# A change to a kernel

A Trainium2 kernel in raw Bass for eight cores. Each change is traced through the code before it is run; then its result is given, and at the end why.

## The kernel

This version passes the check below. Parts that the changes do not touch are left out, as marked.

~~~python
from contextlib import ExitStack
import numpy as np
import concourse.bass as bass
from concourse import mybir
F32 = mybir.dt.float32
F32R = mybir.dt.float32r
BF16 = mybir.dt.bfloat16
U32 = mybir.dt.uint32
ALU = mybir.AluOpType
ACT = mybir.ActivationFunctionType
AX = mybir.AxisListType.X
P = 128
CORES = 8
B, L, D = 1, 512, 128
T = L // P
INTER = 512
C1 = INTER // P
H = 16
G = 4
NG = H // G
LD, HD = 32, 64
HD2 = 8
# ... lines 23 to 27 left out
NEG = -1e30
ROWS = 96
UNITS = 10
PCOL = (0, 512, 1024, 896)
# ... lines 32 to 35 left out
NAT_PIECES = (((0, 3, 0),), ((0, 0, 0), (0, 2, 128)), ((1, 3, 0),), ((1, 0, 0), (1, 2, 128)),
              ((0, 1, 0), (1, 1, 256)))
MAIN_PIECES = (((0, 0, 0),), ((1, 0, 0),), ((0, 1, 0), (0, 3, 384)), ((1, 1, 0), (1, 3, 384)),
# ... lines 39 to 48 left out
        self.scale, self.inv, self.mg = scale, inv, mg
class LayerSems:
    def __init__(self, sem, i):
# ... lines 52 to 58 left out
        self.res = sem(f"l{i}_res")
# ... lines 60 to 66 left out
class AttentionSems(LayerSems):
    def __init__(self, sem, i):
        LayerSems.__init__(self, sem, i)
        self.q = sem(f"l{i}_q")
        self.qh = sem(f"l{i}_qh")
        self.ql = sem(f"l{i}_ql")
        self.nat = sem(f"l{i}_nat")
        self.mx = sem(f"l{i}_mx")
        self.ml = sem(f"l{i}_ml")
        self.mt = sem(f"l{i}_mt")
        self.mr = sem(f"l{i}_mr")
        self.main = sem(f"l{i}_main")
        self.ex = sem(f"l{i}_ex")
# ... lines 80 to 88 left out
        self.kh = sem(f"l{i}_kh")
        self.kl = sem(f"l{i}_kl")
        self.pk = sem(f"l{i}_pk")
        self.vp = sem(f"l{i}_vp")
        self.qst = [sem(f"l{i}_qst{j}") for j in range(2)] if i == 1 else None
# ... lines 94 to 106 stand in the diff
class Fp4Sems(LayerSems):
    def __init__(self, sem, i):
        LayerSems.__init__(self, sem, i)
# ... lines 110 to 135 left out
def wait(eng, sem, count):
    if count > 0:
        eng.wait_ge(sem, count)
# ... lines 139 to 141 left out
    for _ in range(times):
# ... lines 143 to 149 left out
        last = dve.bn_stats(k.stats[:, t, :], k.x[:, t, :])
# ... lines 151 to 156 left out
        last = dve.bn_aggr(k.mv[:, t, :], k.stats[:, t, :])
# ... lines 158 to 168 left out
        last = dve.tensor_scalar(k.nrm[:, t, :], k.x[:, t, :], k.mv[:, t, 0:1],
                                 k.rstd[:, t:t + 1], ALU.subtract, ALU.mult)
# ... lines 171 to 178 left out
        last = pe.transpose(bank[:, n * P:(n + 1) * P], src[:, t, :], k.ident[:, :])
    last.then_inc(s.tr, 1)
def turned(act, k, s, a, bank):
    act.wait_ge(s.tr, a + 1)
    act.activation(k.nT[:, cols_of(a)], bank[:, 0:HT * P], ACT.Copy).then_inc(s.nT, 1)
# ... lines 184 to 190 left out
        last = pe.matmul(out, k.w1[:, c * P:(c + 1) * P], k.nT[:, cols_of(a)],
                         start=True, stop=True)
# ... lines 193 to 208 left out
def mlp_bias(pool, k, s, a):
    pool.wait_ge(s.n, a + 1)
    pool.tensor_tensor(k.x[:, half_of(a), :], k.x[:, half_of(a), :],
                       k.b2[:, :].unsqueeze(1).to_broadcast([P, HT, D]), ALU.add).then_inc(s.xb, 1)
def mlp_residual(dve, k, s, a):
    dve.wait_ge(s.y, a + 1)
    dve.wait_ge(s.xb, a + 1)
    xs = k.x[:, half_of(a), :].rearrange("p t d -> p (t d)")
    dve.scalar_tensor_tensor(xs, k.bank[5 + 2 * a][:, 0:HT * P], 0.5, xs, ALU.mult, ALU.add)\
# ... lines 218 to 224 stand in the diff
    pair, u = divmod(n - PAIR_UNITS - 1, PAIR_UNITS)
    return pair if u == 0 and 0 <= pair < 2 * NG else None
def project_at(n):
    g, u = divmod(n - 4, UNITS)
    return g + 2 if u == 0 and 0 <= g < NG - 2 else None
def group_done(n, latent, after):
    g, u = divmod(n - main_lag(latent) - (UNITS - 1) - after, UNITS)
    return g if u == 0 and 0 <= g < NG else None
def steps(latent):
# ... lines 234 to 254 stand in the diff
    lag = main_lag(latent)
    spare = Spare(k)
    free = [[], []]
    def take(*readers):
        i = spare.next
        for sem, count in free[i]:
            wait(pe, sem, count)
        free[i] = readers
        return spare.take()
# ... lines 264 to 277 stand in the diff
                if g == 0:
                    pe.wait_ge(s.kl, 1)
# ... lines 280 to 295 stand in the diff
            where, what = out[:, first:first + P], mask[:, :]
        else:
            step = diagonals[1] - first
            where = out[:, :].rearrange("p (n c) -> p n c", c=P)[:, first // P::step // P, :]
            what = mask[:, :].unsqueeze(1).to_broadcast([P, 2, P])
        return pe.matmul(where, k.ident_b[:, :], what, start=False, stop=True)
    def maxima(pair):
        out = take((s.ml, pair + 1))
        g, h = divmod(2 * pair, G)
# ... lines 305 to 338 stand in the diff
            for h in range(G):
                c = PCOL[j] + (t - j) * P
                last = row_sum(g, h, t, k.probs[:, g % 2, h, c:c + P],
                               (j, t) == (KEY_ORDER[0], 0) and (latent or g % SET == 0),
                               (j, t) == (KEY_ORDER[-1], T - 1) and g % SET == SET - 1)
# ... lines 344 to 350 stand in the diff
        for t in range(1, T):
            for h in range(G):
                last = row_sum(g, h, t, k.psum[:, g % 2, h, (t - 1) * P:t * P], False,
                               (g, t) == (SET - 1, T - 1))
        if g < NG - 2:
            last.then_inc(s.den, 1)
    def values(g, j):
        if j == KEY_ORDER[0]:
            if g < NG - 1:
                wait(pe, s.yt, g)
            else:
                pe.wait_ge(s.mx, ALL_UNITS)
            if latent:
                pe.wait_ge(s.ln, 1)
            else:
                pe.wait_ge(s.v, 1)
# ... lines 367 to 373 stand in the diff
            else:
                c = (G * g + h) * HD2
                val, pr = k.v5[:, j, c:c + 32], k.pdec
            w = L - j * P if latent else min(L - j * P, (T - 1) * P)
            parts = ((0, w, j == KEY_ORDER[0]),)
            if not latent and j == KEY_ORDER[1]:
                parts = ((0, w - P, False), (w - P, w, False))
            for c0, c1, first in parts:
                last = pe.matmul(k.bank[VALUE_BANKS[g]][h * 32:(h + 1) * 32, j * P + c0:j * P + c1], val,
                                 pr[:, g % 2, h, PCOL[j] + c0:PCOL[j] + c1],
                                 start=first, stop=(j == KEY_ORDER[-1]))
        if j == KEY_ORDER[-1]:
            last.then_inc(s.pv, 1)
    def project(g):
        out = take((s.qh, g + 1), (s.ql, g + 1))
        pe.matmul(out[:, :], k.wqk[:, g, :, :].rearrange("p c j -> p (c j)"), k.nT[:, :],
                  start=True, stop=True).then_inc(s.q, 1)
    def project_all(w, done, hi, lo):
        out = take((hi, 1), (lo, 1))
        pe.matmul(out[:, :], w[:, :], k.nT[:, :], start=True, stop=True).then_inc(done, 1)
# ... lines 394 to 397 left out
    def all_values():
        out = take((s.ln if latent else s.v, 1))
        w = LD if latent else D
        for t in range(T):
# ... lines 402 to 410 left out
        project(1)
    else:
        project_all(k.wk5, s.pk, s.kh, s.kl)
# ... lines 414 to 427 stand in the diff
        pair = maxima_at(n)
        if pair is not None:
            maxima(pair)
        for i, j in enumerate(KEY_ORDER):
            g = group_done(n, latent, VALUES_AFTER[not latent] + 2 * i)
# ... lines 433 to 437 left out
        for i, j in enumerate(KEY_ORDER):
# ... lines 439 to 441 left out
        if n == ALL_UNITS + lag - 2:
            sums(NG - 1, KEY_ORDER[0])
        if n == ALL_UNITS + lag - 1 and latent:
            sums_of_tiles(NG - 2)
        if n == ALL_UNITS + SPREAD_AFTER:
            pe.wait_ge(s.mx, ALL_UNITS)
            pe.wait_ge(s.ml, 2 * NG)
            for a in HALVES:
                att_spread(pe, k, s, 0, a)
        if n < lag:
            warm(pe, k, 3, WARM["natural"])
    if latent:
        values(NG - 1, KEY_ORDER[0])
    for j in KEY_ORDER[1:]:
        sums(NG - 1, j)
    if not latent:
        for g in range(NG - 1):
            for i, j in enumerate(KEY_ORDER):
                if UNITS * g + lag + UNITS - 1 + VALUES_AFTER[1] + 2 * i >= ALL_UNITS + lag:
                    values(g, j)
        values(NG - 1, KEY_ORDER[0])
# ... lines 463 to 469 stand in the diff
    return range(SET * which, SET * (which + 1))
def att_spread(pe, k, s, which, a):
    pe.wait_ge(s.rd, which + 1)
    if which == 1:
        pe.wait_ge(s.yt, NG - 1)
    out = k.bank[SPREAD_BANKS[which][a]]
    for n, g in enumerate(groups_of(which)):
        for m, t in enumerate(tiles_of(a)):
# ... lines 478 to 490 left out
def att_tail_tensor(pe, k, s, latent, after_half):
    pe.wait_ge(s.ex, ALL_UNITS)
# ... lines 493 to 502 left out
def att_scalar(act, k, s, latent, after_values=None):
    lag = main_lag(latent)
    spare = Spare(k)
    def maxima(pair):
        bank = spare.take()
        act.wait_ge(s.mt, pair + 1)
        wait(act, s.mst[pair % 2], 32 * (pair // 2))
        act.activation(k.mrow[:, 0, pair % 2, :], bank[0:2 * T, 0:P], ACT.Copy).then_inc(s.mr, 1)
    def exps(n):
        g, u = divmod(n, UNITS)
        if u == 0:
            wait(act, s.den, g - 1)
            if latent:
                wait(act, s.ps, 3 * (g - 1))
                wait(act, s.pv, g - 1)
            else:
                wait(act, s.dc, g - 1)
                wait(act, s.dd, g - 1)
        act.wait_ge(s.main, n + 1)
# ... lines 522 to 528 stand in the diff
            act.activation(k.probs[:, g % 2, head, PCOL[j]:PCOL[j] + 512], src[:, :], ACT.Exp)\
               .then_inc(s.ex, 1)
    def project(g):
        bank = spare.take()
        act.wait_ge(s.q, g + 1)
        wait(act, s.qst[g % 2], 48 * (g // 2))
        act.activation(k.qpair[:, 2 * (g % 2), :], bank[:, :], ACT.Copy).then_inc(s.qh, 1)
    def project_all(i, done, hi):
# ... lines 537 to 548 stand in the diff
        act.activation(k.kst[0:ROWS, 0, :], bank[0:ROWS, :], ACT.Copy).then_inc(s.kh, 1)
    def all_values():
        bank = spare.take()
        act.wait_ge(s.vp, 1)
        if latent:
            act.activation(k.latn[:, :, :].rearrange("p t c -> p (t c)"),
                           bank[:, 0:T * LD], ACT.Copy).then_inc(s.ln, 1)
        else:
            act.activation(k.v5[:, :, 0:D], bank[:, :].rearrange("p (t c) -> p t c", t=T),
                           ACT.Copy).then_inc(s.v, 1)
    def weighted(g):
        act.wait_ge(s.pv, g + 1)
        act.activation(k.yT[:, g, :], k.bank[VALUE_BANKS[g]][:, :], ACT.Copy).then_inc(s.yt, 1)
# ... lines 562 to 567 left out
    else:
        project_all(0, s.pk, s.kh)
        project_all(2, s.q, s.qh)
    all_values()
# ... lines 572 to 580 stand in the diff
            exps(n - lag)
        g = project_at(n) if latent else None
        if g is not None:
            project(g)
        pair = maxima_at(n)
        if pair is not None:
            maxima(pair)
        g = group_done(n, latent, VALUES_AFTER[not latent] + 2 * T)
# ... lines 589 to 594 left out
def att_vector(dve, k, s, latent):
    spare = Spare(k)
    def top(n):
        g, u = divmod(n, UNITS)
        dve.wait_ge(s.nat, n + 1)
# ... lines 600 to 606 stand in the diff
                src[:, 0:len(pieces) * w].rearrange("p (h c) -> p h c", c=w), AX, ALU.max, negate=True)
        else:
            for h, i, c in pieces:
                last = dve.tensor_reduce(k.nmax[:, g % 2, j + h, i:i + 1], src[:, c:c + (i + 1) * P],
                                         AX, ALU.max, negate=True)
        last.then_inc(s.mx, 1)
    def low_maxima(pair):
        bank = spare.take()
        dve.wait_ge(s.mr, pair + 1)
        wait(dve, s.mst[pair % 2], 32 * (pair // 2))
        dve.tensor_tensor(k.mrow[:, 1, pair % 2, :], bank[0:2 * T, 0:P],
                          k.mrow[:, 0, pair % 2, :].bitcast(F32), ALU.subtract).then_inc(s.ml, 1)
    def project(g):
        bank = spare.take()
        dve.wait_ge(s.qh, g + 1)
        wait(dve, s.qst[g % 2], 48 * (g // 2))
        c = 2 * (g % 2)
        dve.tensor_tensor(k.qpair[:, c + 1, :], bank[:, :], k.qpair[:, c, :].bitcast(F32),
                          ALU.subtract).then_inc(s.ql, 1)
    def project_all(i, hi, lo):
        bank = spare.take()
        dve.wait_ge(hi, 1)
        dve.tensor_tensor(k.split[:, i + 1, :], bank[:, :], k.split[:, i, :].bitcast(F32),
                          ALU.subtract).then_inc(lo, 1)
    def latent_rows():
        bank = spare.take()
        dve.wait_ge(s.kh, 1)
        lo = k.kst[64:96, 0, :]
        dve.tensor_tensor(lo, bank[64:96, :], lo.bitcast(F32), ALU.subtract).then_inc(s.kl, 1)
    def decays(pair):
        g, heads = pair // 2, DVE_DECAYS[pair // 2]
        own = [h for h in heads if h // 2 == pair % 2]
        if own:
            decay(dve, k, s, g, own, s.dd if own[-1] == heads[-1] else None, PARTS)
    lag = main_lag(latent)
    if latent:
        project(0)
        latent_rows()
        project(1)
    else:
# ... lines 647 to 652 stand in the diff
        g = project_at(n - 1) if latent else None
        if g is not None:
            project(g)
        pair = maxima_at(n - 1)
        if pair is not None:
            low_maxima(pair)
        if not latent:
            pair, u = divmod(n - lag - PAIR_UNITS - DECAY_AFTER, PAIR_UNITS)
# ... lines 661 to 665 left out
        for pair in (2 * NG - 2, 2 * NG - 1):
            decays(pair)
INVERSE_AT = 38
def att_inverse(dve, k, s, latent, which):
    dve.wait_ge(s.den, SET if which == 0 else NG - 1 if latent else NG)
    if which == 0:
        dve.wait_ge(k.row_masks, 1)
# ... lines 673 to 680 left out
    dve.scalar_tensor_tensor(k.rparts[:, :], k.rhigh[:, :].bitcast(F32), k.minus_low[:, :],
                             k.rden[:, :], ALU.mult, ALU.add).then_inc(s.rd, 1)
def att_normalise(dve, k, s, which):
    dve.wait_ge(s.yt, SET * (which + 1))
    for a in HALVES:
        dve.wait_ge(s.bc, 2 * which + a + 1)
        y = k.yT[:, SET * which:SET * (which + 1), cols_of(a)]
        dve.tensor_tensor(y, y, k.bank[SPREAD_BANKS[which][a]][:, :].rearrange("p (g c) -> p g c", g=SET),
                          ALU.mult).then_inc(s.yn, 1)
def att_residual(dve, k, s, a):
    dve.wait_ge(s.out, a + 1)
    xs = k.x[:, half_of(a), :].rearrange("p t d -> p (t d)")
    dve.tensor_tensor(xs, k.bank[2 + a][:, 0:HT * P], xs, ALU.add).then_inc(s.res, 1)
def decay(eng, k, s, g, heads, done, pieces):
    wait(eng, s.pv, g - 1)
    for pair in sorted({h // 2 for h in heads}):
        for c0, c1 in pieces:
            eng.wait_ge(s.ex, UNITS * g + PAIR_UNITS * pair + PIECE_UNITS[c1])
            for h in heads:
                if h // 2 == pair:
                    last = eng.tensor_tensor(k.pdec[:, g % 2, h, c0:c1], k.probs[:, g % 2, h, c0:c1],
                                             k.decay[:, c0:c1], ALU.mult)
# ... lines 703 to 729 stand in the diff
        pool.wait_ge(s.ps, n + 1)
        pool.tensor_tensor(out[:, :, P:], out[:, :, P:], p[:, :, PCOL[2]:PCOL[2] + 2 * P], ALU.add)\
            .then_inc(s.ps, 1)
        pool.wait_ge(s.ps, n + 2)
# ... lines 734 to 747 stand in the diff
    def copies(g):
        c, heads = 2 * (g % 2), slice(G * g, G * g + G)
        def high(r):
            sp.wait_ge(s.qh, g + 1)
            sp.dma_start(k.stack[r:r + LD, heads, :].bitcast(F32), k.qpair[:, c, :].bitcast(F32))\
              .then_inc(s.qst[g % 2], 16)
        def low():
            sp.wait_ge(s.ql, g + 1)
            sp.dma_start(k.stack[LD:2 * LD, heads, :].bitcast(F32), k.qpair[:, c + 1, :].bitcast(F32))\
              .then_inc(s.qst[g % 2], 16)
        return high, low
    def rows(pair):
        heads = slice(2 * pair, 2 * pair + 2)
        att_sync_maxima(sp, k, s, pair, [k.stack[ROWS + r:ROWS + r + 1, heads, :] for r in range(2)])
    for g in range(2):
        high, low = copies(g)
# ... lines 764 to 767 left out
    rows(0)
    high2(0)
    high2(2 * LD)
    rows(1)
    low2()
    rows(2)
    high3(0)
    high3(2 * LD)
    rows(3)
    low3()
    for pair in range(4, 2 * NG):
        rows(pair)
def att_sync_maxima(sp, k, s, pair, rows):
    for r, ready in enumerate((s.mr, s.ml)):
        sp.wait_ge(ready, pair + 1)
        sp.dma_start(rows[r].bitcast(F32), k.mrow[:, r, pair % 2, :].bitcast(F32))\
# ... lines 784 to 803 stand in the diff
def unit_h(a):
    return 2 + a
UNIT_BLOCKS = (HT * D // BLK,) * 2 + (HT * FI // BLK,) * 2
# ... lines 807 to 823 left out
def fp4_gate_up(pe, k, s, a, before):
    pe.wait_ge(s.nT, a + 1)
    wait(pe, s.hm, HT * a)
    if a == 0:
        pe.wait_ge(before.res, 2)
# ... lines 829 to 833 left out
def fp4_turn_product(pe, k, s, a):
    ready = rounded(pe, s, unit_h(a))
    wait(pe, s.hT, HT * a)
# ... lines 837 to 851 left out
def fp4_gate(act, k, s, a):
    wait(act, s.hm, HT * a)
# ... lines 854 to 856 left out
def fp4_copy_product(act, k, s, a):
    wait(act, s.dn, a)
    for n in range(HT):
        bank = k.bank[4 + n]
        act.wait_ge(s.ht, HT * a + n + 1)
        act.activation(k.hqT[0:FR, n, FT - 1, :], bank[0:FR, (FT - 1) * P:FT * P], ACT.Copy)
        act.activation(k.hqT[:, n, 0:FT - 1, :].rearrange("p c t -> p (c t)"),
                       bank[:, 0:(FT - 1) * P], ACT.Copy).then_inc(s.hT, 1)
def fp4_quantise(dve, s, unit, ready, src, xn, q, out):
    nb = src.shape[1] // HT
    tiles = tuple(enumerate((slice(0, nb), slice(nb, 2 * nb))))
# ... lines 868 to 877 left out
    for h, i in tiles:
        dve.wait_ge(s.dq, n + (h + 3))
        dve.reciprocal(q.inv[:, i], q.scale[:, i]).then_inc(s.dq, 1)
# ... lines 881 to 917 left out
def fp4_residual(dve, k, s, a):
    dve.wait_ge(s.dn, a + 1)
    xs = k.x[:, half_of(a), :].rearrange("p t d -> p (t d)")
    dve.scalar_tensor_tensor(xs, k.bank[7 - a][:, 0:HT * P], 0.5, xs, ALU.mult, ALU.add)\
       .then_inc(s.res, 1)
# ... lines 923 to 937 left out
def build(nc, a):
    ctx = ExitStack()
    with ctx:
        k = Buffers()
        def sb(name, shape, dt=F32):
            return ctx.enter_context(nc.sbuf_tensor(name, shape, dt))
        def sem(name):
            return ctx.enter_context(nc.semaphore(name))
        k.bank = [ctx.enter_context(nc.psum_tensor(f"bank{i}", [P, 512], F32)) for i in range(8)]
        k.x = sb("x", [P, T, D])
        k.ident = sb("ident", [P, P])
        k.ident_b = sb("ident_b", [P, P], BF16)
        k.mask_q = sb("mask_q", [P, P], BF16)
# ... lines 951 to 957 stand in the diff
        k.b2 = sb("b2", [P, D])
        k.wkv = sb("wkv", [P, 3, LD])
        k.wqk = sb("wqk", [P, NG, LD, G])
        k.wvo = sb("wvo", [P, NG, D])
        k.dsel = sb("dsel", [P, T * NG, LD])
        k.bsel = sb("bsel", [P, T * NG, P], F32R)
        k.wq5 = sb("wq5", [P, P])
# ... lines 965 to 971 stand in the diff
        k.stats = sb("stats", [P, T, 6])
        k.mv = sb("mv", [P, T, 2])
        k.ve = sb("ve", [P, T])
# ... lines 975 to 981 stand in the diff
        k.latn = sb("latn", [P, T, LD])
        k.v5 = sb("v5", [P, T, D + 32 - HD2])
# ... lines 984 to 992 stand in the diff
        k.rparts = sb("rparts", [P, P], F32R)
        k.minus_low = sb("minus_low", [P, 1])
        low = sb("low", [P, G, T * NG])
        k.gate_act = sb("gate_act", [P, 2])
        k.probs = sb("probs", [P, 2, G, PW])
        k.arena = sb("arena", [P, 2 * G * PW])
        k.pdec = k.arena[:, :].rearrange("p (a h c) -> p a h c", a=2, h=G)
        k.psum = k.arena[:, 2048:2048 + 2 * G * 3 * P].rearrange("p (a h c) -> p a h c", a=2, h=G)
# ... lines 1001 to 1017 left out
        def quant_buffers(n):
            nb = n // BLK
            return Quant(scale=cut(nb), inv=cut(nb), mg=cut(n).rearrange("p (n c) -> p n c", c=BLK))
# ... lines 1021 to 1023 left out
        flat = k.probs[:, :, :, :].rearrange("p a h c -> p (a h c)")
        cut = cutter(flat)
        wout = cut(H // 2, D)
        wqT, wkT, wvT = cut(H // 2, P), cut(H // 2, LD), cut(H // 2, LD)
        bsel_raw = cut(T * NG, P)
# ... lines 1029 to 1032 left out
        v, w_n = (w.rearrange("p (n c) -> p n c", c=BLK) for w in (w4, wn))
        on_blocks = [P, WCOLS // BLK, BLK]
        kinds = (MlpSems, AttentionSems, MlpSems, Fp4Sems, AttentionSems, Fp4Sems)
        S = [kinds[i](sem, i) for i in range(len(kinds))]
# ... lines 1037 to 1044 stand in the diff
        k.loaded, k.row_masks, k.ld_rest, k.act_w = (ld_x0, ld_x1), row_masks, ld_rest, act_w
        block = ctx.enter_context(nc.Block())
        x_dram = a["L0_attn_x_bld"].rearrange("b (t p) d -> p (b t) d", p=P)
        out_dram = a["out"].rearrange("b (t p) d -> p (b t) d", p=P)
        def load(eng, dst, src, done):
            eng.dma_start(dst, src).then_inc(done, 16)
        @block.sync
        def _(sp):
            load(sp, k.x[:, half_of(0), :], x_dram[:, half_of(0), :], ld_x0)
            load(sp, k.x[:, half_of(1), :], x_dram[:, half_of(1), :], ld_x1)
            load(sp, k.w1[:, :], a["L0_ffn_W1"], ld_mlp)
            sp.dma_start(k.b1[:, :], a["L0_ffn_b1"].rearrange("(c p) -> p c", p=P),
                         allow_slow_non_contiguous=True).then_inc(ld_mlp, 16)
            load(sp, k.w2[:, :, :], a["L0_ffn_W2"].rearrange("(c p) n -> p c n", p=P), ld_mlp)
            load(sp, k.b2[:, :], a["L0_ffn_b2"].rearrange("(o n) -> o n", o=1).to_broadcast([P, D]),
                 ld_mlp)
            for i in range(3):
                load(sp, k.wkv[:, i, :], a["L0_attn_Wkv_down"], ld_rest)
            sp.wait_ge(zeroed, 1)
            gate = w4[:, 0:FT * P].rearrange("p (c n) -> p c n", c=FT)
            up = w4[:, FT * P:2 * FT * P].rearrange("p (c n) -> p c n", c=FT)
            for w, n in ((gate, "L1_ffn_w_gate"), (up, "L1_ffn_w_up")):
                load(sp, w[:, 0:FT - 1, :], a[n][0:(FT - 1) * P, :].rearrange("(c p) n -> p c n", p=P),
                     ld_w4)
                load(sp, w[0:FR, FT - 1, :], a[n][(FT - 1) * P:FI, :], ld_w4)
            load(sp, w4[:, 2 * FT * P:], a["L1_ffn_w_down"], ld_w4)
            load(sp, wattn[:, :], a["L1_attn_W_attn"], ld_l4)
            load(sp, k.wv5[:, :], a["L1_attn_W_attn"][:, 2 * D:], ld_l4)
            load(sp, k.decay[:, :], a["decay"], ld_l4)
            sp.wait_ge(zeroed, 2)
            for h in range(H):
# ... lines 1076 to 1086 stand in the diff
                sp.dma_start(out_dram[:, half_of(h), :], k.x[:, half_of(h), :]).then_inc(stored, 16)
            sp.wait_ge(stored, 32)
        @block.gpsimd
        def _(pool):
            pool.memset(k.half_neg[:, :], -0.5)
            pool.memset(k.ident[:, :], 0.0).then_inc(by_pool, 1)
            pool.wait_ge(by_pool, 1)
            pool.affine_select(out=k.ident[:, :], in_=k.ident[:, :], compare_op=ALU.not_equal, fill=1.0,
                               base=0, pattern=[[-1, P]], channel_multiplier=1).then_inc(made, 1)
            pool.memset(w4, 0.0).then_inc(zeroed, 1)
# ... lines 1097 to 1099 left out
            pool.tensor_scalar(k.b2[:, :], k.b2[:, :], 0.5, 1.0, ALU.mult, ALU.mult)\
                .then_inc(by_pool, 1)
            pool.wait_ge(by_pool, 2)
            for h in HALVES:
                mlp_bias(pool, k, S[0], h)
            pool.memset(k.wp5[:, :, :], 0.0).then_inc(zeroed, 1)
            pool.memset(k.ident_b[:, :], 0.0)
            pool.memset(k.mask_q[:, :], 0.0)
            pool.memset(k.mask_k[:, :], 0.0)
# ... lines 1109 to 1115 stand in the diff
                pool.affine_select(out=k.ident_b[:, :], in_=k.ident_b[:, :], compare_op=ALU.not_equal,
                                   fill=1.0, base=0, pattern=[[-1, P]], channel_multiplier=1)\
                    .then_inc(picked, 1)
                pool.affine_select(out=k.mask_q[:, :], in_=k.mask_q[:, :], compare_op=ALU.is_ge,
                                   fill=NEG, base=0, pattern=[[-1, P]], channel_multiplier=1)\
                    .then_inc(picked, 1)
                pool.affine_select(out=k.mask_k[:, :], in_=k.mask_k[:, :], compare_op=ALU.is_ge,
                                   fill=NEG, base=0, pattern=[[1, P]], channel_multiplier=-1)\
                    .then_inc(picked, 1)
                pool.affine_select(out=low[:, :, :], in_=low[:, :, :], compare_op=ALU.not_equal, fill=-1.0,
                                   base=-T * NG, pattern=[[-32, G], [-1, T * NG]], channel_multiplier=1)\
                    .then_inc(picked, 1)
                ln_rstd(pool, k, S[1], 0)
                for part in range(2):
                    own = k.dsel[:, :, part * T * NG:(part + 1) * T * NG]
                    pool.affine_select(out=own, in_=own, compare_op=ALU.not_equal, fill=1.0, base=0,
                                       pattern=[[1, T * NG], [-1, T * NG]], channel_multiplier=0)\
                        .then_inc(picked, 1)
                ln_rstd(pool, k, S[1], 1)
                sel = bsel_raw[:, :, :].rearrange("p g (h c) -> p g h c", h=G)
                for part in range(2):
                    if part == 1:
                        pool.wait_ge(picked, 7)
                    pool.affine_select(out=sel, in_=sel, compare_op=ALU.not_equal, fill=1.0,
                                       base=-T * NG * part,
                                       pattern=[[-1, T * NG], [-32, G], [0, LD]], channel_multiplier=1)\
# ... lines 1142 to 1162 stand in the diff
            pool.tensor_tensor(wn, wn, wmg, ALU.subtract).then_inc(w4q, 1)
            pool.wait_ge(w4q, 2)
            pool.tensor_tensor(v, w_n, wscale.unsqueeze(2).to_broadcast(on_blocks), ALU.mult)\
# ... lines 1166 to 1184 left out
        def _(act):
# ... lines 1186 to 1191 left out
            act.wait_ge(made, 1)
# ... lines 1193 to 1208 left out
            act.activation(k.wvo[:, :, :].rearrange("p g d -> p (g d)"), k.bank[0][:, :], ACT.Copy)\
               .then_inc(act_w, 1)
            def selector():
                act.wait_ge(picked, 8)
                act.activation(k.bsel[:, :, :], bsel_raw[:, :, :], ACT.Copy)
            att_scalar(act, k, S[1], True, selector)
            act.wait_ge(ld_l4, 16 * (3 + H))
# ... lines 1216 to 1218 left out
            act.wait_ge(w4t, 1)
            for i in range(2):
                act.activation(k.wgu[:, i, :], k.bank[i][:, 0:FI], ACT.Copy)
# ... lines 1222 to 1227 stand in the diff
                                      wattn[:, c + LD:c + D].rearrange("p (g r) -> p g r", g=NG - 1),
                                      ACT.Copy, scale=scale)
            last.then_inc(act_w, 1)
# ... lines 1231 to 1236 left out
            act.activation(k.gate_act[:, 0:1], k.half_neg[:, 0:1], ACT.Silu)
            gated(S[3])
            act.activation(k.gate_act[:, 0:1], k.half_neg[:, 0:1], ACT.Exp)
            att_scalar(act, k, S[4], False)
            act.activation(k.gate_act[:, 0:1], k.half_neg[:, 0:1], ACT.Silu)
            gated(S[5])
        @block.vector
        def _(dve):
# ... lines 1245 to 1249 left out
            def scale_weights():
                dve.wait_ge(ld_w4, 80)
                link(dve.tensor_reduce(wscale, v, AX, ALU.max, apply_absolute_value=True))
                link(dve.tensor_scalar(wscale, wscale, 1.0 / 6.0, 1e-12, ALU.mult, ALU.max))
                link(dve.reciprocal(winv, wscale))
                link(dve.tensor_scalar(winv, winv, TIES_DOWN, None, ALU.mult))
            def magnify_weights():
                link(dve.tensor_tensor(w_n, v, winv.unsqueeze(2).to_broadcast(on_blocks), ALU.mult))
                link(dve.tensor_scalar(wmg.bitcast(U32), wn.bitcast(U32), 0x7F800000, None,
                                       ALU.bitwise_and))
                dve.tensor_scalar(wmg, wmg, 1.0, MAGIC, ALU.max, ALU.mult).then_inc(w_scaled, 1)
            def low_rows():
                dve.wait_ge(picked, 4)
# ... lines 1263 to 1271 stand in the diff
                for h in HALVES:
                    fp4_product(dve, k, s, h)
                for h in HALVES:
# ... lines 1275 to 1313 left out
        def _(pe):
            pe.wait_ge(made, 1)
            warm(pe, k, 0, WARM["start"])
            def score_weights(odd):
                rows = slice(odd * HD, (odd + 1) * HD)
# ... lines 1319 to 1333 left out
            for h in range(H):
                rows = slice((h % 2) * HD, (h % 2 + 1) * HD)
# ... lines 1336 to 1342 left out
            pe.wait_ge(picked, 6)
# ... lines 1344 to 1363 left out
            def gated(s, before, last):
# ... lines 1365 to 1371 left out
                for h in HALVES:
                    if h == 1:
                        pe.wait_ge(s.sg, 2 * HT)
                        warm(pe, k, 0, WARM["second"])
                    fp4_turn_product(pe, k, s, h)
                    fp4_down(pe, k, s, h)
            gated(S[3], S[2], False)
            warm(pe, k, 2, WARM["norm"])
# ... lines 1380 to 1386 stand in the diff
_WEIGHTS = ['L0_attn_Wq', 'L0_attn_Wkv_down', 'L0_attn_Wk_up', 'L0_attn_Wv_up',
            'L0_attn_Wout', 'L0_ffn_W1', 'L0_ffn_b1', 'L0_ffn_W2', 'L0_ffn_b2', 'L1_attn_W_attn',
            'L1_attn_W_proj', 'L1_ffn_w_gate', 'L1_ffn_w_up', 'L1_ffn_w_down']
def rows_of_head_pairs(name, w):
# ... lines 1391 to 1393 left out
    return w.reshape(w.shape[0], H // 2, 2 * HD).transpose(2, 1, 0)
def kernel(**inputs):
# ... lines 1396 to 1401 left out
    aps["L0_attn_x_bld"] = nc.dram_tensor("in_x", (B, L, D), F32, kind="ExternalInput").ap()
# ... lines 1403 to 1413 left out
~~~

## The check

Each version is built for the chip and then run in the instruction-level simulator with its race detector on. The run must end, and the outputs must be finite and agree with the reference within bounds. A version can fail by a data race, a semaphore race, a deadlock, NaN or inf, wrong values, a read of memory that it has not written, or a refusal by the build. The simulator fills memory that was never written with NaN and refuses most reads of bytes that still belong to an earlier tile. The race detector takes semaphore waits and drains, with what follows from them, as order. Queue order serves between TensorE's matmuls and transposes, except in the row-tile case below; on another engine it does not order a compute instruction's write after an earlier compute instruction's read, whatever the distance. It also counts as data races, when nothing orders them, two engines on one PSUM bank and 32-partition quadrant, reads included; two matmuls from different row tiles of one tiling mode into one bank and quadrant; and two Pool instructions in which different Q7 cores both read or both write the same 16 partitions, the cores being counted from each operand's start partition. A wait on an engine's compute instruction covers its earlier compute instructions. Most reads of SBUF or PSUM bytes last written under another tensor's name are refused, padding included.

## Change 1, to the kernel above

~~~diff
--- before.py
+++ after.py
@@ -94,13 +94,10 @@
         self.mst = [sem(f"l{i}_mst{j}") for j in range(2)]
         if i == 1:
             self.ps = sem(f"l{i}_ps")
-            self.mk = sem(f"l{i}_mk")
             self.ln = sem(f"l{i}_ln")
         else:
             self.kin = [sem(f"l{i}_kin{j}") for j in range(2)]
             self.qin = [sem(f"l{i}_qin{j}") for j in range(2)]
-            self.kz = sem(f"l{i}_kz")
-            self.kzp = sem(f"l{i}_kzp")
             self.dc = sem(f"l{i}_dc")
             self.dd = sem(f"l{i}_dd")
             self.v = sem(f"l{i}_v")
@@ -218,7 +215,8 @@
        .then_inc(s.res, 1)
 ALL_UNITS = NG * UNITS
 PAIR_UNITS = UNITS // 2
-PAIR_ROWS = 4
+TERMS = 4
+MAX_ROW = TERMS - 1
 def main_lag(latent):
     return 11 if latent else 13
 def maxima_at(n):
@@ -234,21 +232,21 @@
     return range(ALL_UNITS + main_lag(latent))
 class Spare:
     def __init__(self, k):
-        self.k, self.next = k, 0
+        self.k, self.next, self.step = k, 0, 1
     def take(self):
         i = self.next
-        self.next = 1 - i
+        self.next = (i + self.step) % 2
         return self.k.bank[6 + i]
+    def hold(self):
+        self.next, self.step = 1, 0
 VALUE_BANKS = (4,) * (NG - 1) + (1,)
-VALUES_AFTER = (3, 5)
+VALUES_AFTER = (2, 5)
 TILE_SUMS_AFTER = 10
 SUMS_AFTER = (-2, 1, 3, 3)
 KEY_ORDER = (0, 1, 3, 2)
 KEYS_DONE = (7, 9, 10, 9)
-PAIR_KEYS_DONE = (2, 4, 5, 4)
 DVE_DECAYS = ((3,), (3,), (1, 3), (2, 3))
 DECAY_AFTER = 2
-ACT_MASKS = 2
 def att_turn(pe, k, s, a):
     turn(pe, k, s, a, k.bank[4 + a], k.nrm, lambda n: pe.wait_ge(s.n, a + 1))
 def att_tensor(pe, k, s, latent):
@@ -264,14 +262,13 @@
     def queries(rows, g, j, c0, n):
         if latent:
             return k.stack[0:rows, G * g + j, c0:c0 + n]
-        return k.qpair[0:rows, g, c0:c0 + n]
+        return k.qpair[32 * j:32 * j + 32, g, c0:c0 + n]
     def keys(rows, g, j, c0, n):
         if latent:
             return k.kst[0:rows, 0, c0:c0 + n]
-        return k.stack[0:rows, G * g + j, c0:c0 + n]
-    def natural(n):
+        return k.kst[32 * j:32 * j + 32, g, c0:c0 + n]
+    def natural(n, mask=True):
         g, u = divmod(n, UNITS)
-        out = k.bank[u % 2]
         if u == 0:
             if latent:
                 pe.wait_ge(s.qst[g % 2], 48 * (g // 2 + 1))
@@ -280,16 +277,31 @@
                     pe.wait_ge(k.act_w, 1)
             else:
                 pe.wait_ge(s.qin[g > 0], 16 * 3)
-                pe.wait_ge(s.kz, g + 1)
-                pe.wait_ge(s.kzp, g + 1)
+                pe.wait_ge(s.kin[g > 0], 16 * 3)
         wait(pe, s.mx, n - 1)
-        pieces = NAT_PIECES[u % 5]
-        for h, i, c in pieces:
+        if not latent and u % 5 == 4:
+            wait(pe, s.ml, n // PAIR_UNITS)
+        for h, i, c in NAT_PIECES[u % 5]:
             j = 2 * (u // 5) + h
             w = (i + 1) * P
-            pe.matmul(out[:, c:c + w], queries(ROWS, g, j, i * P, P), keys(ROWS, g, j, 0, w),
-                      start=(h, i, c) == pieces[0], stop=False)
-        forbid(out, [c + i * P for _, i, c in pieces], k.mask_q).then_inc(s.nat, 1)
+            bank, c, first = place(u, h, c, u % 2, 7)
+            pe.matmul(bank[:, c:c + w], queries(ROWS, g, j, i * P, P), keys(ROWS, g, j, 0, w),
+                      start=first, stop=False)
+        if mask:
+            natural_mask(n)
+    def place(u, h, c, bank, second):
+        if not latent and u % 5 == 4 and h == 1:
+            return k.bank[second], 0, True
+        return k.bank[bank], c, h == 0 and c == 0 or u % 5 != 4 and c == 0
+    def natural_mask(n):
+        u = n % UNITS
+        masked(u, [(h, c, i * P) for h, i, c in NAT_PIECES[u % 5]], u % 2, 7, k.mask_q).then_inc(s.nat, 1)
+    def masked(u, pieces, bank, second, mask):
+        if not latent and u % 5 == 4:
+            for out, (_, _, d) in zip((k.bank[bank], k.bank[second]), pieces):
+                last = forbid(out, [d], mask)
+            return last
+        return forbid(k.bank[bank], [c + d for _, c, d in pieces], mask)
     def forbid(out, diagonals, mask):
         first = diagonals[0]
         if len(diagonals) == 1:
@@ -305,34 +317,29 @@
         pe.wait_ge(s.mx, PAIR_UNITS * (pair + 1))
         pe.transpose(out[0:2 * T, 0:P], k.nmax[:, g % 2, h:h + 2, :].rearrange("p h t -> p (h t)"),
                      k.ident[:, :]).then_inc(s.mt, 1)
-    def main(n):
+    def main(n, mask=True):
         g, u = divmod(n, UNITS)
-        out = k.bank[2 + u % 2]
         if u % PAIR_UNITS == 0:
             pe.wait_ge(s.mst[u // PAIR_UNITS], 32 * (g + 1))
         wait(pe, s.ex, n - 1)
-        pieces = MAIN_PIECES[u % 5]
-        for h, j, c in pieces:
+        if not latent and n == PAIR_UNITS - 1:
+            pe.wait_ge(s.v, 1)
+        for h, j, c in MAIN_PIECES[u % 5]:
             w = L - j * P
             head = 2 * (u // 5) + h
-            key_rows = ROWS + 2 if latent else ROWS + PAIR_ROWS * (1 + u // PAIR_UNITS)
-            last = pe.matmul(out[:, c:c + w], keys(key_rows, g, head, j * P, P),
-                             queries(key_rows, g, head, j * P, w),
-                             start=(h, j, c) == pieces[0], stop=latent and (h, j, c) == pieces[-1])
-        if latent:
-            last.then_inc(s.main, 1)
-            return
-        forbid(out, [c for _, _, c in MAIN_PIECES[u % 5]], k.mask_k).then_inc(s.main, 1)
+            bank, c, first = place(u, h, c, 2 + u % 2, 6)
+            pe.matmul(bank[:, c:c + w], keys(ROWS + 2, g, head, j * P, P),
+                      queries(ROWS + 2, g, head, j * P, w), start=first, stop=False)
+        if mask:
+            main_mask(n)
+    def main_mask(n):
+        u = n % UNITS
+        masked(u, [(h, c, 0) for h, _, c in MAIN_PIECES[u % 5]], 2 + u % 2, 6, k.mask_k).then_inc(s.main, 1)
     def row_sum(g, h, t, src, first, last):
         return pe.matmul(k.bank[5][h * 32:(h + 1) * 32, 0:P], k.dsel[:, t * NG + g, :], src,
                          start=first, stop=last)
-    def keys_masked(g, j):
-        pe.wait_ge(s.mk, 2 * T * g + T + KEY_ORDER.index(j) + 1)
     def sums(g, j):
-        if latent:
-            keys_masked(g, j)
-        else:
-            pe.wait_ge(s.ex, UNITS * g + KEYS_DONE[j])
+        pe.wait_ge(s.ex, UNITS * g + KEYS_DONE[j])
         if g >= SET and j == KEY_ORDER[0]:
             pe.wait_ge(s.dsb, 1)
         for t in range(j, T):
@@ -344,7 +351,7 @@
         if j == KEY_ORDER[-1]:
             last.then_inc(s.den, 1)
     def sums_of_tiles(g):
-        keys_masked(g, KEY_ORDER[-1])
+        pe.wait_ge(s.ex, UNITS * (g + 1))
         for h in range(G):
             row_sum(g, h, 0, k.probs[:, g % 2, h, 0:P], g == 0, False)
         pe.wait_ge(s.ps, 3 * (g + 1))
@@ -367,7 +374,7 @@
                 pe.wait_ge(s.dc, g + 1)
                 pe.wait_ge(s.dd, g + 1)
         if latent:
-            keys_masked(g, j)
+            pe.wait_ge(s.ex, UNITS * g + KEYS_DONE[j])
         for h in range(G):
             if latent:
                 val, pr = k.latn[:, j, :], k.probs
@@ -414,14 +421,19 @@
         project_all(k.wq5, s.q, s.qh, s.ql)
     if not latent:
         all_values()
+        spare.hold()
     warm(pe, k, 3, WARM["rows"][latent])
     for n in steps(latent):
+        together = not latent and lag <= n < ALL_UNITS
         if n < ALL_UNITS:
-            natural(n)
+            natural(n, mask=not together)
         if latent and n == 1:
             all_values()
         if n >= lag:
-            main(n - lag)
+            main(n - lag, mask=not together)
+        if together:
+            natural_mask(n)
+            main_mask(n - lag)
         g = project_at(n) if latent else None
         if g is not None:
             project(g)
@@ -463,7 +475,7 @@
     for j in KEY_ORDER[1:]:
         values(NG - 1, j)
 SET = 2
-SPREAD_BANKS = ((6, 7), (0, 4))
+SPREAD_BANKS = ((0, 7), (6, 4))
 SPREAD_AFTER = 6
 TINY = 1e-30
 def groups_of(which):
@@ -522,7 +534,11 @@
         src = k.bank[2 + u % 2]
         h, j, _ = MAIN_PIECES[u % 5][0]
         head = 2 * (u // 5) + h
-        if j == 2:
+        if j == 2 and not latent:
+            for h, bank in enumerate((src, k.bank[6])):
+                last = act.activation(k.probs[:, g % 2, head + h, PCOL[2]:], bank[:, 0:2 * P], ACT.Exp)
+            last.then_inc(s.ex, 1)
+        elif j == 2:
             act.activation(k.probs[:, g % 2, head:head + 2, PCOL[2]:],
                            src[:, :].rearrange("p (h c) -> p h c", h=2), ACT.Exp).then_inc(s.ex, 1)
         else:
@@ -537,12 +553,6 @@
         bank = spare.take()
         act.wait_ge(done, 1)
         act.activation(k.split[:, i, :], bank[:, :], ACT.Copy).then_inc(hi, 1)
-    def mask_keys(g):
-        act.wait_ge(s.kin[g > 0], 16 * 3)
-        for j in range(ACT_MASKS):
-            last = act.activation(k.stack[0:ROWS, G * g + j, :], k.kst[0:ROWS, g, :].bitcast(F32),
-                                  ACT.Copy, scale=k.hmask[0:ROWS, j:j + 1])
-        last.then_inc(s.kz, 1)
     def latent_rows():
         bank = spare.take()
         act.wait_ge(s.pk, 1)
@@ -572,9 +582,7 @@
     if after_values is not None:
         after_values()
     if not latent:
-        act.wait_ge(k.row_masks, 2)
-        for g in range(NG):
-            mask_keys(g)
+        spare.hold()
     copied = 0
     for n in steps(latent):
         if n >= lag:
@@ -600,7 +608,11 @@
         src = k.bank[u % 2]
         j = 2 * (u // 5)
         pieces = NAT_PIECES[u % 5]
-        if len({i for _, i, _ in pieces}) == 1:
+        if not latent and u % 5 == 4:
+            for (h, i, _), bank in zip(pieces, (src, k.bank[7])):
+                last = dve.tensor_reduce(k.nmax[:, g % 2, j + h, i:i + 1], bank[:, 0:(i + 1) * P],
+                                         AX, ALU.max, negate=True)
+        elif len({i for _, i, _ in pieces}) == 1:
             w = (pieces[0][1] + 1) * P
             last = dve.tensor_reduce(
                 k.nmax[:, g % 2, j + pieces[0][0]:j + pieces[-1][0] + 1, pieces[0][1]],
@@ -647,6 +659,8 @@
         project_all(0, s.kh, s.kl)
         project_all(2, s.qh, s.ql)
     spare.take()
+    if not latent:
+        spare.hold()
     for n in steps(latent):
         if n < ALL_UNITS:
             top(n)
@@ -703,27 +717,10 @@
     if done is not None:
         last.then_inc(done, 1)
 def att_gpsimd(pool, k, s, latent):
-    def mask_keys(g):
-        if g == 0:
-            pool.wait_ge(k.row_masks, 2)
-        pool.wait_ge(s.kin[g > 0], 16 * 3)
-        pool.tensor_tensor(k.gate_pool[:, g:g + 1], k.half_neg[:, 0:1], k.half_neg[:, 1:2],
-                           ALU.mult)
-        for j in range(ACT_MASKS, G):
-            last = pool.tensor_scalar(k.stack[0:ROWS, G * g + j, :],
-                                      k.kst[0:ROWS, g, :].bitcast(F32),
-                                      k.hmask[0:ROWS, j:j + 1], 1.0, ALU.mult, ALU.mult)
-        last.then_inc(s.kzp, 1)
-    def mask_keys_after(g, pair):
-        for j in KEY_ORDER:
-            diagonal = k.probs[:, g % 2, 2 * pair:2 * pair + 2, PCOL[j]:PCOL[j] + P]
-            pool.wait_ge(s.ex, UNITS * g + PAIR_UNITS * pair + PAIR_KEYS_DONE[j])
-            pool.affine_select(out=diagonal, in_=diagonal, compare_op=ALU.is_ge, fill=0.0, base=0,
-                               pattern=[[0, 2], [1, P]], channel_multiplier=-1).then_inc(s.mk, 1)
     def sum_tiles(g):
         n = 3 * g
         p, out = k.probs[:, g % 2, :, :], k.psum[:, g % 2, :, :]
-        pool.wait_ge(s.mk, 2 * T * (g + 1))
+        pool.wait_ge(s.ex, UNITS * (g + 1))
         wait(pool, s.den, g - 1)
         pool.tensor_tensor(out, p[:, :, P:L], p[:, :, PCOL[1]:PCOL[1] + 3 * P], ALU.add)\
             .then_inc(s.ps, 1)
@@ -734,14 +731,9 @@
         pool.tensor_tensor(out[:, :, 2 * P:], out[:, :, 2 * P:], p[:, :, PCOL[3]:PCOL[3] + P],
                            ALU.add).then_inc(s.ps, 1)
     if latent:
-        for g in range(NG):
-            for pair in range(2):
-                mask_keys_after(g, pair)
-            if g < NG - 1:
-                sum_tiles(g)
+        for g in range(NG - 1):
+            sum_tiles(g)
     else:
-        for g in range(NG):
-            mask_keys(g)
         for g in range(NG):
             decay(pool, k, s, g, [h for h in range(G) if h not in DVE_DECAYS[g]], s.dc, DECAYED)
 def att_sync(sp, k, s):
@@ -784,20 +776,20 @@
           .then_inc(s.mst[pair % 2], 16)
 def att_sync_all(sp, k, s):
     for part, groups in enumerate((slice(0, 1), slice(1, NG))):
-        for dst, i, high_rows, low_row, hi, lo, done in (
-                (k.kst, 0, (0, 32), 64, s.kh, s.kl, s.kin[part]),
-                (k.qpair, 2, (0, 64), 32, s.qh, s.ql, s.qin[part])):
+        for dst, i, high_terms, low_term, hi, lo, done in (
+                (k.kst, 0, (0, 1), 2, s.kh, s.kl, s.kin[part]),
+                (k.qpair, 2, (0, 2), 1, s.qh, s.ql, s.qin[part])):
             src = k.split[LD:P] if part else k.split[0:LD]
             sp.wait_ge(hi, 1)
-            for r in high_rows:
-                sp.dma_start(dst[r:r + LD, groups, :].bitcast(F32), src[:, i, :].bitcast(F32))\
+            for r in high_terms:
+                sp.dma_start(dst[r:P:TERMS, groups, :].bitcast(F32), src[:, i, :].bitcast(F32))\
                   .then_inc(done, 16)
             sp.wait_ge(lo, 1)
-            sp.dma_start(dst[low_row:low_row + LD, groups, :].bitcast(F32), src[:, i + 1, :].bitcast(F32))\
+            sp.dma_start(dst[low_term:P:TERMS, groups, :].bitcast(F32), src[:, i + 1, :].bitcast(F32))\
               .then_inc(done, 16)
     for pair in range(2 * NG):
-        r = ROWS + PAIR_ROWS * (pair % 2)
-        att_sync_maxima(sp, k, s, pair, [k.qpair[r + 2 * low:r + 2 * low + 2, pair // 2, :]
+        first = 64 * (pair % 2) + MAX_ROW
+        att_sync_maxima(sp, k, s, pair, [k.qpair[first + TERMS * low:first + TERMS * low + 33:32, pair // 2, :]
                                          for low in range(2)])
 def unit_x(a):
     return a
@@ -951,7 +943,6 @@
         k.mask_k = sb("mask_k", [P, P], BF16)
         k.half_neg = sb("half_neg", [P, T])
         k.gate_dve = sb("gate_dve", [P, 1])
-        k.gate_pool = sb("gate_pool", [P, NG])
         k.w1 = sb("w1", [P, INTER])
         k.w2 = sb("w2", [P, C1, D])
         k.b1 = sb("b1", [P, C1])
@@ -965,7 +956,7 @@
         k.wk5 = sb("wk5", [P, P])
         k.wv5 = sb("wv5", [P, D])
         k.wp5 = sb("wp5", [P, NG, D])
-        k.hmask = sb("hmask", [P, G])
+        k.max_keys = sb("max_keys", [P, 1])
         k.wgu = sb("wgu", [P, 2, FI])
         k.wdn = sb("wdn", [P, FT, D])
         k.decay = sb("decay", [P, PW])
@@ -975,7 +966,7 @@
         k.rstd = sb("rstd", [P, T])
         k.nrm = sb("nrm", [P, T, D])
         k.nT = sb("nT", [P, L])
-        k.stack = sb("stack", [ROWS + 2 * G, H, L], F32R)
+        k.stack = sb("stack", [ROWS + 2, H, L], F32R)
         k.qpair = sb("qpair", [P, 4, L], F32R)
         k.kst = sb("kst", [P, NG, L], F32R)
         k.split = sb("split", [P, 4, L], F32R)
@@ -984,9 +975,8 @@
         k.nmax = sb("nmax", [P, 2, G, T])
         k.mrow = sb("mrow", [2 * T, 2, 2, P], F32R)
         k.yT = sb("yT", [P, NG, L])
-        pat = sb("pat", [2 * G, G, L])
         wattn = sb("wattn", [P, 3 * D])
-        hm4 = sb("hm4", [P, 4, G])
+        own_rows = sb("own_rows", [P, G, 2])
         k.den_sb = sb("den_sb", [P, P])
         k.rden = sb("rden", [P, P])
         k.rhigh = sb("rhigh", [P, P], F32R)
@@ -1037,8 +1027,8 @@
         k.x_ready = [None] + [s.res for s in S[:-1]]
         ld_x0, ld_x1, ld_mlp, ld_qk, ld_att, ld_rest, ld_w4, ld_l4 = (
             sem(n) for n in ("ld_x0", "ld_x1", "ld_mlp", "ld_qk", "ld_att", "ld_rest", "ld_w4", "ld_l4"))
-        zeroed, made, picked, by_pool, placed, row_masks = (
-            sem(n) for n in ("zeroed", "made", "picked", "by_pool", "placed", "row_masks"))
+        zeroed, made, picked, by_pool, row_masks = (
+            sem(n) for n in ("zeroed", "made", "picked", "by_pool", "row_masks"))
         pe_w, act_w, dve_w, w_scaled, w4q, w4t = (
             sem(n) for n in ("pe_w", "act_w", "dve_w", "w_scaled", "w4q", "w4t"))
         stored = sem("stored")
@@ -1076,11 +1066,6 @@
                 load(sp, k.wp5[(h % G) * 32:(h % G) * 32 + HD2, h // G, :],
                      a["L1_attn_W_proj"][h * HD2:(h + 1) * HD2, :], ld_l4)
             att_sync(sp, k, S[1])
-            sp.wait_ge(S[1].res, 2)
-            sp.wait_ge(made, 2)
-            for g in range(NG):
-                sp.dma_start(k.stack[ROWS:ROWS + 2 * G, G * g:G * g + G, :].bitcast(F32),
-                             pat[:, :, :]).then_inc(placed, 16)
             att_sync_all(sp, k, S[4])
             for h in HALVES:
                 sp.wait_ge(S[-1].res, h + 1)
@@ -1109,7 +1094,7 @@
             pool.memset(bsel_raw[:, :, :], 0.0)
             pool.memset(low[:, :, :], 0.0)
             pool.memset(k.dsel[:, :, :], 0.0)
-            pool.memset(hm4[:, :, :], 1.0)
+            pool.memset(own_rows[:, :, :], 0.0)
             pool.memset(k.kst[:, 0, :].bitcast(F32), 1.0).then_inc(zeroed, 1)
             pool.wait_ge(zeroed, 3)
             def selectors():
@@ -1142,21 +1127,9 @@
                         .then_inc(picked, 1)
             selectors()
             pool.memset(k.v5[:, :, :], 0.0)
-            pool.affine_select(out=hm4[:, :, :], in_=hm4[:, :, :], compare_op=ALU.is_ge, fill=0.0, base=0,
-                               pattern=[[-32, 4], [-HD2, G]], channel_multiplier=1)\
-                .then_inc(by_pool, 1)
-            pool.wait_ge(by_pool, 3)
-            pool.affine_select(out=hm4[:, :, :], in_=hm4[:, :, :], compare_op=ALU.is_ge, fill=0.0,
-                               base=HD2 - 1, pattern=[[32, 4], [HD2, G]], channel_multiplier=-1)\
-                .then_inc(by_pool, 1)
-            pool.memset(pat[:, :, :], 0.0).then_inc(by_pool, 1)
-            for part in range(2):
-                pool.wait_ge(by_pool, 5 + part)
-                heads = pat[:, :, :].rearrange("p (a h) c -> p a h c", a=2)
-                pool.affine_select(out=heads, in_=heads,
-                                   compare_op=ALU.not_equal, fill=1.0, base=-2 * part,
-                                   pattern=[[-PAIR_ROWS, 2], [-1, 2], [0, L]], channel_multiplier=1)\
-                    .then_inc(by_pool if part == 0 else made, 1)
+            pool.affine_select(out=own_rows[:, :, :], in_=own_rows[:, :, :], compare_op=ALU.not_equal,
+                               fill=-2.0, base=-MAX_ROW, pattern=[[-32, G], [-TERMS, 2]],
+                               channel_multiplier=1).then_inc(by_pool, 1)
             pool.wait_ge(w_scaled, 1)
             pool.tensor_tensor(wn, wn, wmg, ALU.add).then_inc(w4q, 1)
             pool.wait_ge(w4q, 1)
@@ -1222,6 +1195,13 @@
             act.activation(k.wdn[0:FR, FT - 1, :], k.bank[4][0:FR, (FT - 1) * P:FT * P], ACT.Copy)
             act.activation(k.wdn[:, 0:FT - 1, :].rearrange("p c n -> p (c n)"),
                            k.bank[4][:, 0:(FT - 1) * P], ACT.Copy).then_inc(act_w, 1)
+            act.wait_ge(row_masks, 2)
+            for j in range(2):
+                act.wait_ge(S[1].qst[j], 48 * 2)
+            every = k.half_neg[:, 0:1].to_broadcast([P, NG * L])
+            act.activation(k.kst[:, :, :].rearrange("p g n -> p (g n)"), every, ACT.Copy,
+                           scale=k.max_keys[:, 0:1])
+            act.activation(k.qpair[:, :, :].rearrange("p g n -> p (g n)"), every, ACT.Copy, scale=0.0)
             for w, c, scale in ((k.wq5, 0, float(HD2) ** -0.5), (k.wk5, D, 1.0)):
                 act.activation(w[:, 0:LD], wattn[:, c:c + LD], ACT.Copy, scale=scale)
                 last = act.activation(w[:, LD:].rearrange("p (r g) -> p g r", g=NG - 1),
@@ -1263,9 +1243,9 @@
                 dve.tensor_reduce(k.minus_low[:, :], low[:, :, :].rearrange("p h i -> p (h i)"), AX, ALU.min)\
                    .then_inc(row_masks, 1)
             def head_rows():
-                dve.wait_ge(by_pool, 4)
-                dve.tensor_reduce(k.hmask[:, :], hm4[:, :, :].rearrange("p a h -> p h a"), AX, ALU.max)\
-                   .then_inc(row_masks, 1)
+                dve.wait_ge(by_pool, 3)
+                dve.tensor_reduce(k.max_keys[:, :], own_rows[:, :, :].rearrange("p a l -> p (a l)"), AX,
+                                  ALU.min).then_inc(row_masks, 1)
             def gated(s, after):
                 layer_norm(dve, k, s, 1)
                 fp4_scale_x(dve, k, s, 1)
@@ -1380,7 +1360,6 @@
             for h in HALVES:
                 att_turn(pe, k, S[4], h)
             pe.wait_ge(act_w, 3)
-            pe.wait_ge(placed, 64)
             att_tensor(pe, k, S[4], False)
             att_tail_tensor(pe, k, S[4], False, lambda: None)
             gated(S[5], S[4], True)
~~~

### Trace

1. The diff in order.
- Semaphores `mk`, `kz`, `kzp`, later `placed`, go.
- `TERMS = 4`, `MAX_ROW = 3` replace `PAIR_ROWS`.
- `Spare.hold` pins the spare to bank 7.
- `VALUES_AFTER` goes from (3, 5) to (2, 5).
- Non-latent `queries` and `keys` read 32 rows per head of `qpair` and `kst`.
- `place`, `masked`, `natural_mask`, `main_mask` split unit 4 over two banks (second: 7 natural, 6 main); latent `main` is now masked on PE.
- Waits on `mk` become waits on `ex`; `kz` waits become `kin`.
- `SPREAD_BANKS` becomes ((0,7),(6,4)).
- `exps` and `top` read the second bank; ACT, DVE and Pool lose the head masks.
- `att_sync_all` scatters with partition step 4; the maxima go to rows 3 and 7 of each head's 32.
- `max_keys` and `own_rows` replace `hmask`, `hm4`, `pat`; `stack` has 98 rows.
- ACT fills `kst` and `qpair` before the layer-4 weights.

2. Row layout. Does head j own rows 32j..32j+31 with matching terms? Source row r = 8d-block j plus d lands at 4r + t = 32j + 4d + t. Keys: high in t = 0, 1, low in 2. Queries: high in 0 and 2, low in 1. The products are kh·qh, kh·ql, kl·qh. Part 1 moves 96 source rows into [32, 3, 512]; source row 3r + g matches the "p (r g)" weight order. Only DMAs step partitions by 4 or 32, in dim 0. The layout agrees.

3. Fourth-term rows. `own_rows` is -2 where p = 3 + 32a + 4l. The reduce with `ALU.min` gives -2 or 0, times -0.5 gives 1 or 0 in `kst`. `qpair` is zeroed by `scale=0.0`. Natural passes thus add 0, main passes add high maximum (row 3) and low maximum (row 7). Pair 1 starts at 64 + 3; slice 67:100:32 gives rows 67 and 99, heads 2 and 3. Two rows of 512 hold the 8 × 128 maxima.

4. Can a maxima DMA write rows that natural still reads? Pair 0 writes rows 3, 35, 7, 39 of its group; pair 1's natural reads rows 64 up. Pair 0's own naturals finish before `mx >= 5`, which the transpose awaits, ahead of `mr` and `ml`. Main waits `mst` at 32(g+1). Ordered.

5. Who writes `kst` and `qpair` first? ACT writes all 128 partitions and all four groups. Latent readers of `kst`: the earlier `exps` waited `main` up to 40, covering PE's earlier naturals too. Latent readers of `qpair` are DMAs and DVE's `project`; `qst[j] >= 96` is both uses of 48, and the `low` DMAs among them waited DVE's `ql`. The later DMAs wait `kh` or `qh`, incremented by ACT after the fill, so the overwrite is ordered. PE waits `qin` and `kin` at 48 = three DMAs. `half_neg` precedes `made`, which ACT awaits. Closed.

6. `row_masks` at 2 is awaited earlier by ACT. `own_rows` is memset before the `zeroed` 3 wait; its `affine_select` brings `by_pool` to 3 (ident, b2, own_rows), matching `head_rows`. The call site of `head_rows` lies in omitted lines, so a cycle with DVE there is not shown.

7. Row tiles: do two heads meet in one bank? Units 0 to 3 of `NAT_PIECES` hold one head each. Unit 4 puts head 0 in bank 0 or 1 and head 1 in bank 7. Main unit 4 uses bank 2 or 3, and 6. Reuse of banks 0–3 two units later waits `mx` or `ex` at n-1, so the earlier unit was read out. The mask uses `ident_b` with 128 rows, a different tiling mode. The Trainium skill (TensorE, packing) admits tile rows 0, 32, 64, 96, so head 3's start at 96 is legal.

8. Start flags. Unit 1: c = 0 starts, c = 128 does not. Non-latent unit 4: both start, in separate banks. Latent unit 4: h = 1, c = 256 gives False. Masks: natural unit 1 gives columns 0 and 384; natural unit 4 latent 128 and 384; split natural 128 in each bank; split main 0. In the `together` span, natural and main groups stay open at once, but in different banks; the Trainium skill (PSUM) confines clearing to one bank. Correct.

9. Bank 7. Project takes are 6, 7, 6, then `hold`, identical on PE, ACT and DVE. Natural 4 writes bank 7 after `qin`, whose DMAs waited `qh` and `ql`. Maxima 0 at n = 6 waits `mx >= 5`, covering both reduces. Natural 9 waits `ml >= 1`; DVE does `low_maxima(0)` at step 7. Natural 14 waits 2, done at step 12; natural 39 waits 7, done at step 37. No cycle: ACT's maxima at step 36 follows `exps(23)`, whose main mask PE issues in step 36.

10. Bank 6. All_values is read by ACT; main 4 waits `s.v`. Main 9 waits `ex >= 8`, past unit 4. `exps` increments once after both reads. Each ACT half writes 256 columns from `PCOL[2]`.

11. Latent masks. `mask_k` is the third `picked`; PE waits 6. `exp` gives 0 above the diagonal. Are all keys exponentiated at `KEYS_DONE`? For j = 0 units 5 and 6 end at 7; j = 1 and 3 at 9; j = 2 at 10. `sum_tiles` waits all ten. Buffer reuse in `exps` still waits `den`, `ps`, `pv`. The removed Pool rewrite leaves no other dependant.

12. Timing of `VALUES_AFTER` 2: values of g = 2 end at n = 48, and `weighted(2)` falls at n = 50, the last step of 51. `values(g+1)` at main index 10g+21 waits `yt`, which ACT gives at 10g+19. No deadlock.

13. Spread: which = 0 at n = 46 writes banks 0 and 7 after `mx` 40 and `ml` 8; the last maxima is at n = 41. Which = 1 writes 6 and 4 after `ex` 40 and `yt` 3. Bank 6's last reader, ACT's `exps`, is covered; in the latent case `ml` 8 covers it. Any warm matmuls in the tail are in omitted lines.

14. In the printed lines every new access has its wait. The riskiest is natural's second piece in bank 7, shared with the maxima, closed by `wait(pe, s.ml, n // PAIR_UNITS)`. What remains is the unseen place of `head_rows`, and the build's handling of row tile 96. The forecast is a pass.

Verdict before the run: it passes the check (chance of passing: 77 in 100).

### Result

The version passed the check. It also gave the right result on a Trainium2 chip.

## Why change 1 passed

A near version failed with a data race:

~~~text
PsumBankConflict: PSUM bank conflict (core 0): PE WRITE(bank0) and the earlier PE WRITE(bank0) both use PSUM bank 0, partitions 0-31, and nothing orders them: the earlier instruction is PE instruction #670 and engine PE is only synchronized with PE instructions through #664. PSUM collision: two Tensor Engine matmuls from different row tiles (stationary operands at SBUF partitions 0 and 32, tiling mode 32x128) write the same PSUM bank quadrant (partitions 0-127 and 0-127) without ordering. The PE array runs different row tiles of one tiling mode concurrently; on trn2 this is NRT error 1004 (PSUM_COLLISION) at 4 or more fp32 columns per matmul and silently wrong sums at 1-2 columns.
[cut]
~~~

From that version to this one (the hunks that bear on the fault; 2 others are left out):

~~~diff
--- before.py
+++ after.py
@@ -233,9 +233,11 @@
 class Spare:
     def __init__(self, k):
-        self.k, self.next = k, 0
+        self.k, self.next, self.step = k, 0, 1
     def take(self):
         i = self.next
-        self.next = 1 - i
+        self.next = (i + self.step) % 2
         return self.k.bank[6 + i]
+    def hold(self):
+        self.next, self.step = 1, 0
 VALUE_BANKS = (4,) * (NG - 1) + (1,)
 VALUES_AFTER = (2, 5)
@@ -279,15 +280,27 @@
                 pe.wait_ge(s.kin[g > 0], 16 * 3)
         wait(pe, s.mx, n - 1)
-        pieces = NAT_PIECES[u % 5]
-        for h, i, c in pieces:
+        if not latent and u % 5 == 4:
+            wait(pe, s.ml, n // PAIR_UNITS)
+        for h, i, c in NAT_PIECES[u % 5]:
             j = 2 * (u // 5) + h
             w = (i + 1) * P
-            pe.matmul(out[:, c:c + w], queries(ROWS, g, j, i * P, P), keys(ROWS, g, j, 0, w),
-                      start=(h, i, c) == pieces[0], stop=False)
+            bank, c, first = place(u, h, c, u % 2, 7)
+            pe.matmul(bank[:, c:c + w], queries(ROWS, g, j, i * P, P), keys(ROWS, g, j, 0, w),
+                      start=first, stop=False)
         if mask:
             natural_mask(n)
+    def place(u, h, c, bank, second):
+        if not latent and u % 5 == 4 and h == 1:
+            return k.bank[second], 0, True
+        return k.bank[bank], c, h == 0 and c == 0 or u % 5 != 4 and c == 0
     def natural_mask(n):
         u = n % UNITS
-        forbid(k.bank[u % 2], [c + i * P for _, i, c in NAT_PIECES[u % 5]], k.mask_q).then_inc(s.nat, 1)
+        masked(u, [(h, c, i * P) for h, i, c in NAT_PIECES[u % 5]], u % 2, 7, k.mask_q).then_inc(s.nat, 1)
+    def masked(u, pieces, bank, second, mask):
+        if not latent and u % 5 == 4:
+            for out, (_, _, d) in zip((k.bank[bank], k.bank[second]), pieces):
+                last = forbid(out, [d], mask)
+            return last
+        return forbid(k.bank[bank], [c + d for _, c, d in pieces], mask)
     def forbid(out, diagonals, mask):
         first = diagonals[0]
@@ -307,20 +320,20 @@
     def main(n, mask=True):
         g, u = divmod(n, UNITS)
-        out = k.bank[2 + u % 2]
         if u % PAIR_UNITS == 0:
             pe.wait_ge(s.mst[u // PAIR_UNITS], 32 * (g + 1))
         wait(pe, s.ex, n - 1)
+        if not latent and n == PAIR_UNITS - 1:
+            pe.wait_ge(s.v, 1)
         for h, j, c in MAIN_PIECES[u % 5]:
             w = L - j * P
             head = 2 * (u // 5) + h
-            key_rows = ROWS + 2
-            pe.matmul(out[:, c:c + w], keys(key_rows, g, head, j * P, P),
-                      queries(key_rows, g, head, j * P, w),
-                      start=(h, j, c) == MAIN_PIECES[u % 5][0], stop=False)
+            bank, c, first = place(u, h, c, 2 + u % 2, 6)
+            pe.matmul(bank[:, c:c + w], keys(ROWS + 2, g, head, j * P, P),
+                      queries(ROWS + 2, g, head, j * P, w), start=first, stop=False)
         if mask:
             main_mask(n)
     def main_mask(n):
         u = n % UNITS
-        forbid(k.bank[2 + u % 2], [c for _, _, c in MAIN_PIECES[u % 5]], k.mask_k).then_inc(s.main, 1)
+        masked(u, [(h, c, 0) for h, _, c in MAIN_PIECES[u % 5]], 2 + u % 2, 6, k.mask_k).then_inc(s.main, 1)
     def row_sum(g, h, t, src, first, last):
         return pe.matmul(k.bank[5][h * 32:(h + 1) * 32, 0:P], k.dsel[:, t * NG + g, :], src,
@@ -409,4 +422,5 @@
     if not latent:
         all_values()
+        spare.hold()
     warm(pe, k, 3, WARM["rows"][latent])
     for n in steps(latent):
@@ -521,5 +535,9 @@
         h, j, _ = MAIN_PIECES[u % 5][0]
         head = 2 * (u // 5) + h
-        if j == 2:
+        if j == 2 and not latent:
+            for h, bank in enumerate((src, k.bank[6])):
+                last = act.activation(k.probs[:, g % 2, head + h, PCOL[2]:], bank[:, 0:2 * P], ACT.Exp)
+            last.then_inc(s.ex, 1)
+        elif j == 2:
             act.activation(k.probs[:, g % 2, head:head + 2, PCOL[2]:],
                            src[:, :].rearrange("p (h c) -> p h c", h=2), ACT.Exp).then_inc(s.ex, 1)
@@ -564,4 +582,6 @@
     if after_values is not None:
         after_values()
+    if not latent:
+        spare.hold()
     copied = 0
     for n in steps(latent):
@@ -589,5 +609,9 @@
         j = 2 * (u // 5)
         pieces = NAT_PIECES[u % 5]
-        if len({i for _, i, _ in pieces}) == 1:
+        if not latent and u % 5 == 4:
+            for (h, i, _), bank in zip(pieces, (src, k.bank[7])):
+                last = dve.tensor_reduce(k.nmax[:, g % 2, j + h, i:i + 1], bank[:, 0:(i + 1) * P],
+                                         AX, ALU.max, negate=True)
+        elif len({i for _, i, _ in pieces}) == 1:
             w = (pieces[0][1] + 1) * P
             last = dve.tensor_reduce(
@@ -636,4 +660,6 @@
         project_all(2, s.qh, s.ql)
     spare.take()
+    if not latent:
+        spare.hold()
     for n in steps(latent):
         if n < ALL_UNITS:
~~~

The split scores could most easily have broken in unit 4, the only unit where two heads share one output bank. `qpair[32 * j:32 * j + 32, g, ...]` and the matching `kst` slice make each head its own 32-row tile, so heads 0 and 1 start at partitions 0 and 32. The PSUM page says two TensorE writes from different row tiles of one tiling mode into one bank and quadrant collide; queue order does not help.

The near version wrote both pieces to one `out`, the bank that its mask names as `k.bank[u % 2]`. Its message names bank 0, starts 0 and 32, mode 32x128. That fits natural unit 4: `u % 2` is 0 and the heads are 0 and 1; unit 9 would use bank 1 and starts 64 and 96. The message names no source line, but the other natural units on bank 0 hold one head each and `wait(pe, s.mx, n - 1)` keeps them apart, so no other printed score write fits. Main unit 4 shared bank 2 in the same way, but no run shows it failing.

Here `place` returns `k.bank[second], 0, True` for head 1: bank 7 for natural, bank 6 for main. `top` and `exps` read those banks, and `hold()` pins the spare to bank 7. `wait(pe, s.ml, n // PAIR_UNITS)` and the `s.v` wait order reuse. In the kernel before the change, the score operands started at row 0 with 96 or more rows, so the scores had no second row tile.

The trace in hindsight. Step 7 decided it: units 0 to 3 hold one head each, and unit 4's second head goes to bank 7 or 6. Steps 9 and 10 close the reuse of those banks: natural 9 waits `ml` at 1, natural 39 at 7, main 9 waits `ex` at 8.

Step 6 left the call site of `head_rows` open, step 13 the warm matmuls, and step 14 row tile 96; the pass settles these for this build, and the right result on the chip covers the run made there. Step 7's statement on main unit 4 rests partly on the left-out end of `MAIN_PIECES`, which the printed `exps` branch for `j == 2` supports.

To carry over. When a change cuts matmul operands down to 32-row slices at different start partitions, list for each output bank and quadrant which row tiles of one tiling mode write it, and give each such row tile its own bank or quadrant, or an ordering. Then check the readers and the reuse waits of any bank newly taken.
